# Layer 1 attention: new step table for the shared PSUM bank, and a new order of the mask and query work in the GpSimd `prepare`

A Trainium2 kernel in raw Bass, reviewed for correctness before it was run.

## The reference

~~~python
import numpy as np
import jax
import jax.numpy as jnp
def _softmax(x, axis=-1):
    return jax.nn.softmax(x, axis=axis)
def _gelu(x):
    return jax.nn.gelu(x, approximate=True)
def _silu(x):
    return jax.nn.silu(x)
def _sigmoid(x):
    return jax.nn.sigmoid(x)
def _layernorm(x, axis=-1, eps=1e-05):
    m = jnp.mean(x, axis=axis, keepdims=True)
    v = jnp.var(x, axis=axis, keepdims=True)
    return (x - m) / jnp.sqrt(v + eps)
def _scatter_add(tgt, idx, src, axis=0):
    return tgt.at[idx].add(src)
def _segment_sum(src, seg, n):
    return jax.ops.segment_sum(src, seg, n)
kernel_name = 'mk_flamingo_gated_d2_seqx_r8_271824'
def setup_inputs(seed: int=0):
    np.random.seed(seed)
    _w = jnp.asarray
    def _rec_inputs():
        import jax
        import jax.numpy as jnp
        _rk = jax.random.key(seed)
        x = -0.0002928 + 1 * jax.random.normal(jax.random.fold_in(_rk, 1), (32, 56, 128), jnp.float32)
        _lenS = 56 - jax.random.randint(jax.random.fold_in(_rk, 7), (32,), 0, max(1, 56 // 4) + 1, jnp.int32)
        _lenS2 = 1500 - jax.random.randint(jax.random.fold_in(_rk, 8), (32,), 0, max(1, 1500 // 4) + 1, jnp.int32)
        _ctx_1024P = jax.random.normal(jax.random.fold_in(_rk, 11), (32, 16, 128), jnp.float32)
        _ctx_1024c = jax.random.dirichlet(jax.random.fold_in(_rk, 511), 0.3 * jnp.ones((16,), jnp.float32), (32, 1500))
        _ctx_1024t = jnp.einsum('bsk,bkd->bsd', _ctx_1024c, _ctx_1024P)
        _ctx_1024t = _ctx_1024t * jax.lax.rsqrt(jnp.mean(jnp.square(_ctx_1024t)) + 1e-12) * 0.953939
        ctx_1024 = -1.39393e-06 + 0.999914 * (_ctx_1024t + 0.3 * jax.random.normal(jax.random.fold_in(_rk, 611), (32, 1500, 128), jnp.float32))
        _validS = jnp.arange(56)[None, :] < _lenS[:, None]
        _validS2 = jnp.arange(1500)[None, :] < _lenS2[:, None]
        _causal = jnp.tril(jnp.ones((56, 56), dtype=bool))
        mask_BxSxS2_bk1 = jnp.broadcast_to(_validS2[:, None, :], (32, 56, 1500))
        _g = jax.random.normal(jax.random.fold_in(_rk, 9001), (2, 2), jnp.float32)
        _g = jnp.sign(_g) * jnp.maximum(jnp.abs(_g), 1.0) + (_g == 0) * 1.0
        g_xattn = _g[0]
        g_ffn = _g[1]
        return (x, ctx_1024, mask_BxSxS2_bk1, g_xattn, g_ffn)
    x, ctx_1024, mask_BxSxS2_bk1, g_xattn, g_ffn = _rec_inputs()
    def _L0_xattn_setup():
        import jax, jax.numpy as jnp
        import numpy as np
        import math
        DIM = 128
        H = 16
        HD = DIM // H // 2
        DEPTH = 4
        LAMBDA_INIT = 0.8 - 0.6 * math.exp(-0.3 * DEPTH)
        SCALE = HD ** (-0.5)
        EPS = 1e-05
        def _sdpa(q, k, v):
            scores = jnp.einsum('bhqd,bhkd->bhqk', q * SCALE, k)
            p = jax.nn.softmax(scores, axis=-1)
            return jnp.einsum('bhqk,bhkd->bhqd', p, v)
        key = jax.random.key(seed)
        ks = jax.random.split(key, 12)
        B, Nq, Nk = (2, 256, 256)
        s = DIM ** (-0.5)
        return {'query': jax.random.normal(ks[0], (B, Nq, DIM), jnp.float32), 'key_': jax.random.normal(ks[1], (B, Nk, DIM), jnp.float32), 'value': jax.random.normal(ks[2], (B, Nk, DIM), jnp.float32), 'Wq': jax.random.normal(ks[3], (DIM, DIM), jnp.float32) * s, 'Wk': jax.random.normal(ks[4], (DIM, DIM), jnp.float32) * s, 'Wv': jax.random.normal(ks[5], (DIM, DIM), jnp.float32) * s, 'Wp': jax.random.normal(ks[6], (DIM, DIM), jnp.float32) * s, 'bp': jnp.zeros((DIM,), jnp.float32), 'lq1': jax.random.normal(ks[7], (HD,), jnp.float32) * 0.1, 'lk1': jax.random.normal(ks[8], (HD,), jnp.float32) * 0.1, 'lq2': jax.random.normal(ks[9], (HD,), jnp.float32) * 0.1, 'lk2': jax.random.normal(ks[10], (HD,), jnp.float32) * 0.1, 'subln_w': jnp.ones((2 * HD,), jnp.float32)}
    _L0_xattn_all = _L0_xattn_setup()
    _L0_xattn_in = {k: v for k, v in _L0_xattn_all.items() if k in ('Wq', 'Wk', 'Wv', 'Wp', 'bp', 'lq1', 'lk1', 'lq2', 'lk2', 'subln_w')}
    del _L0_xattn_all
    def _L0_ffn_setup():
        import jax, jax.numpy as jnp
        import numpy as np
        QMAX = 127.0
        def _quant_dequant(w):
            scale = jnp.max(jnp.abs(w), axis=-1, keepdims=True) / QMAX
            scale = jnp.maximum(scale, 1e-08)
            q = jnp.clip(jnp.round(w / scale), -QMAX, QMAX)
            return q * scale
        key = jax.random.key(seed)
        ks = jax.random.split(key, 7)
        B, S, D, F, E, NS = (2, 256, 128, 256, 8, 1)
        std = 1.0 / np.sqrt(D)
        x = jax.random.normal(ks[0], (B, S, D), dtype=jnp.float32)
        router_w = _quant_dequant(jax.random.normal(ks[1], (E, D), dtype=jnp.float32) * std)
        router_b = jnp.zeros((E,), dtype=jnp.float32)
        w_up = _quant_dequant(jax.random.normal(ks[2], (E, F, D), dtype=jnp.float32) * std)
        w_down = _quant_dequant(jax.random.normal(ks[3], (E, D, F), dtype=jnp.float32) / np.sqrt(F))
        shared_w_up = _quant_dequant(jax.random.normal(ks[4], (NS, F, D), dtype=jnp.float32) * std)
        shared_w_down = _quant_dequant(jax.random.normal(ks[5], (NS, D, F), dtype=jnp.float32) / np.sqrt(F))
        return {'x': x, 'router_w': router_w, 'router_b': router_b, 'w_up': w_up, 'w_down': w_down, 'shared_w_up': shared_w_up, 'shared_w_down': shared_w_down}
    _L0_ffn_all = _L0_ffn_setup()
    _L0_ffn_in = {k: v for k, v in _L0_ffn_all.items() if k in ('router_w', 'router_b', 'w_up', 'w_down', 'shared_w_up', 'shared_w_down')}
    del _L0_ffn_all
    def _L1_xattn_setup():
        import jax, jax.numpy as jnp
        import numpy as np
        B, S, D, H = (2, 256, 128, 16)
        HD = D // H
        def _split_heads(x):
            b, s, _ = x.shape
            return x.reshape(b, s, H, HD).transpose(0, 2, 1, 3)
        key = jax.random.key(seed)
        ks = jax.random.split(key, 12)
        scale = 1.0 / np.sqrt(D)
        inp = {'query': jax.random.normal(ks[0], (B, S, D), jnp.float32), 'key': jax.random.normal(ks[1], (B, S, D), jnp.float32), 'value': jax.random.normal(ks[2], (B, S, D), jnp.float32), 'mask': jnp.broadcast_to(jnp.triu(jnp.ones((S, S), jnp.bool_), k=1), (B, S, S)), 'Wq': jax.random.normal(ks[3], (D, D), jnp.float32) * scale, 'bq': jnp.zeros((D,), jnp.float32), 'Wk': jax.random.normal(ks[4], (D, D), jnp.float32) * scale, 'bk': jnp.zeros((D,), jnp.float32), 'Wv': jax.random.normal(ks[5], (D, D), jnp.float32) * scale, 'bv': jnp.zeros((D,), jnp.float32), 'Wo': jax.random.normal(ks[6], (D, D), jnp.float32) * scale, 'bo': jnp.zeros((D,), jnp.float32)}
        return inp
    _L1_xattn_all = _L1_xattn_setup()
    _L1_xattn_in = {k: v for k, v in _L1_xattn_all.items() if k in ('Wq', 'bq', 'Wk', 'bk', 'Wv', 'bv', 'Wo', 'bo')}
    del _L1_xattn_all
    def _L1_ffn_setup():
        import jax, jax.numpy as jnp
        import numpy as np
        TOP_K = 2
        key = jax.random.key(seed)
        k1, k2, k3, k4 = jax.random.split(key, 4)
        B, T, D, H, E = (2, 256, 128, 256, 8)
        x = jax.random.normal(k1, (B, T, D), dtype=jnp.float32)
        w12 = jax.random.normal(k2, (E, 2 * H, D), dtype=jnp.float32) * D ** (-0.5)
        w3 = jax.random.normal(k3, (E, D, H), dtype=jnp.float32) * H ** (-0.5)
        gate_w = jax.random.normal(k4, (E, D), dtype=jnp.float32) * D ** (-0.5)
        return {'x': x, 'w12': w12, 'w3': w3, 'gate_w': gate_w}
    _L1_ffn_all = _L1_ffn_setup()
    _L1_ffn_in = {k: v for k, v in _L1_ffn_all.items() if k in ('w12', 'w3', 'gate_w')}
    del _L1_ffn_all
    return {'x': x, 'ctx_1024': ctx_1024, 'mask_BxSxS2_bk1': mask_BxSxS2_bk1, 'g_xattn': g_xattn, 'g_ffn': g_ffn, 'L0_xattn_Wq': _L0_xattn_in['Wq'], 'L0_xattn_Wk': _L0_xattn_in['Wk'], 'L0_xattn_Wv': _L0_xattn_in['Wv'], 'L0_xattn_Wp': _L0_xattn_in['Wp'], 'L0_xattn_bp': _L0_xattn_in['bp'], 'L0_xattn_lq1': _L0_xattn_in['lq1'], 'L0_xattn_lk1': _L0_xattn_in['lk1'], 'L0_xattn_lq2': _L0_xattn_in['lq2'], 'L0_xattn_lk2': _L0_xattn_in['lk2'], 'L0_xattn_subln_w': _L0_xattn_in['subln_w'], 'L0_ffn_router_w': _L0_ffn_in['router_w'], 'L0_ffn_router_b': _L0_ffn_in['router_b'], 'L0_ffn_w_up': _L0_ffn_in['w_up'], 'L0_ffn_w_down': _L0_ffn_in['w_down'], 'L0_ffn_shared_w_up': _L0_ffn_in['shared_w_up'], 'L0_ffn_shared_w_down': _L0_ffn_in['shared_w_down'], 'L1_xattn_Wq': _L1_xattn_in['Wq'], 'L1_xattn_bq': _L1_xattn_in['bq'], 'L1_xattn_Wk': _L1_xattn_in['Wk'], 'L1_xattn_bk': _L1_xattn_in['bk'], 'L1_xattn_Wv': _L1_xattn_in['Wv'], 'L1_xattn_bv': _L1_xattn_in['bv'], 'L1_xattn_Wo': _L1_xattn_in['Wo'], 'L1_xattn_bo': _L1_xattn_in['bo'], 'L1_ffn_w12': _L1_ffn_in['w12'], 'L1_ffn_w3': _L1_ffn_in['w3'], 'L1_ffn_gate_w': _L1_ffn_in['gate_w']}
def reference(x, ctx_1024, mask_BxSxS2_bk1, g_xattn, g_ffn, L0_xattn_Wq, L0_xattn_Wk, L0_xattn_Wv, L0_xattn_Wp, L0_xattn_bp, L0_xattn_lq1, L0_xattn_lk1, L0_xattn_lq2, L0_xattn_lk2, L0_xattn_subln_w, L0_ffn_router_w, L0_ffn_router_b, L0_ffn_w_up, L0_ffn_w_down, L0_ffn_shared_w_up, L0_ffn_shared_w_down, L1_xattn_Wq, L1_xattn_bq, L1_xattn_Wk, L1_xattn_bk, L1_xattn_Wv, L1_xattn_bv, L1_xattn_Wo, L1_xattn_bo, L1_ffn_w12, L1_ffn_w3, L1_ffn_gate_w):
    import jax
    import jax.numpy as jnp
    def _L0_xattn_ref(query, key_, value, Wq, Wk, Wv, Wp, bp, lq1, lk1, lq2, lk2, subln_w):
        import jax, jax.numpy as jnp
        import numpy as np
        import math
        DIM = 128
        H = 16
        HD = DIM // H // 2
        DEPTH = 4
        LAMBDA_INIT = 0.8 - 0.6 * math.exp(-0.3 * DEPTH)
        SCALE = HD ** (-0.5)
        EPS = 1e-05
        def _sdpa(q, k, v):
            scores = jnp.einsum('bhqd,bhkd->bhqk', q * SCALE, k)
            p = jax.nn.softmax(scores, axis=-1)
            return jnp.einsum('bhqk,bhkd->bhqd', p, v)
        B, Nq, C = query.shape
        Nk = key_.shape[1]
        q = (query @ Wq.T).reshape(B, Nq, 2 * H, HD).transpose(0, 2, 1, 3)
        k = (key_ @ Wk.T).reshape(B, Nk, 2 * H, HD).transpose(0, 2, 1, 3)
        v = (value @ Wv.T).reshape(B, Nk, H, 2 * HD).transpose(0, 2, 1, 3)
        q1, q2 = (q[:, :H], q[:, H:])
        k1, k2 = (k[:, :H], k[:, H:])
        a1 = _sdpa(q1, k1, v)
        a2 = _sdpa(q2, k2, v)
        lam1 = jnp.exp(jnp.sum(lq1 * lk1))
        lam2 = jnp.exp(jnp.sum(lq2 * lk2))
        lam = lam1 - lam2 + LAMBDA_INIT
        attn = a1 - lam * a2
        attn = attn.transpose(0, 2, 1, 3)
        attn = attn * jax.lax.rsqrt(jnp.mean(attn * attn, axis=-1, keepdims=True) + EPS)
        attn = attn * subln_w
        attn = attn * (1.0 - LAMBDA_INIT)
        attn = attn.reshape(B, Nq, C)
        return attn @ Wp.T + bp
    def _L0_ffn_ref(x, router_w, router_b, w_up, w_down, shared_w_up, shared_w_down):
        import jax, jax.numpy as jnp
        import numpy as np
        QMAX = 127.0
        def _quant_dequant(w):
            scale = jnp.max(jnp.abs(w), axis=-1, keepdims=True) / QMAX
            scale = jnp.maximum(scale, 1e-08)
            q = jnp.clip(jnp.round(w / scale), -QMAX, QMAX)
            return q * scale
        B, S, D = x.shape
        E = router_w.shape[0]
        TOPK = 2
        xt = x.reshape(-1, D)
        logits = xt @ router_w.T + router_b
        probs = jax.nn.softmax(logits, axis=-1)
        top_vals, top_idx = jax.lax.top_k(probs, TOPK)
        top_vals = top_vals / jnp.sum(top_vals, axis=-1, keepdims=True)
        combine = jnp.sum(jax.nn.one_hot(top_idx, E, dtype=xt.dtype) * top_vals[..., None], axis=1)
        h = jnp.einsum('td,efd->tef', xt, w_up)
        y = jnp.einsum('tef,edf->ted', jax.nn.silu(h), w_down)
        out = jnp.einsum('ted,te->td', y, combine)
        hs = jnp.einsum('td,sfd->tsf', xt, shared_w_up)
        out = out + jnp.einsum('tsf,sdf->td', jax.nn.silu(hs), shared_w_down)
        return out.reshape(B, S, D)
    def _L1_xattn_ref(query, key, value, mask, Wq, bq, Wk, bk, Wv, bv, Wo, bo):
        import jax, jax.numpy as jnp
        import numpy as np
        B, S, D, H = (2, 256, 128, 16)
        HD = D // H
        def _split_heads(x):
            b, s, _ = x.shape
            return x.reshape(b, s, H, HD).transpose(0, 2, 1, 3)
        q = _split_heads(query @ Wq.T + bq)
        k = _split_heads(key @ Wk.T + bk)
        v = _split_heads(value @ Wv.T + bv)
        scores = jnp.einsum('bhqd,bhkd->bhqk', q, k) / jnp.sqrt(jnp.float32(HD))
        scores = jnp.where(mask[:, None, :, :], jnp.finfo(scores.dtype).min, scores)
        attn = jax.nn.softmax(scores, axis=-1)
        ctx = jnp.einsum('bhqk,bhkd->bhqd', attn, v)
        merged = ctx.transpose(0, 2, 1, 3).reshape(query.shape[0], -1, D)
        out = merged @ Wo.T + bo
        return out
    def _L1_ffn_ref(x, w12, w3, gate_w):
        import jax, jax.numpy as jnp
        import numpy as np
        TOP_K = 2
        E = gate_w.shape[0]
        H = w3.shape[-1]
        scores = jnp.einsum('btd,ed->bte', x, gate_w)
        topk_scores, topk_idx = jax.lax.top_k(scores, TOP_K)
        topk_probs = jax.nn.softmax(topk_scores, axis=-1)
        total_probs = jnp.sum(jax.nn.one_hot(topk_idx, E, dtype=topk_probs.dtype) * topk_probs[..., None], axis=-2)
        h12 = jnp.einsum('btd,ehd->bteh', x, w12)
        h1, h2 = (h12[..., :H], h12[..., H:])
        hidden = jax.nn.silu(h1) * h2
        expert_out = jnp.einsum('bteh,edh->bted', hidden, w3)
        y = jnp.sum(total_probs[..., None] * expert_out, axis=-2)
        return y
    x = x + jnp.tanh(g_xattn[0]) * _L0_xattn_ref(_layernorm(x, axis=-1), ctx_1024, ctx_1024, L0_xattn_Wq, L0_xattn_Wk, L0_xattn_Wv, L0_xattn_Wp, L0_xattn_bp, L0_xattn_lq1, L0_xattn_lk1, L0_xattn_lq2, L0_xattn_lk2, L0_xattn_subln_w)
    x = x + jnp.tanh(g_ffn[0]) * _L0_ffn_ref(_layernorm(x, axis=-1), L0_ffn_router_w, L0_ffn_router_b, L0_ffn_w_up, L0_ffn_w_down, L0_ffn_shared_w_up, L0_ffn_shared_w_down)
    x = x + jnp.tanh(g_xattn[1]) * _L1_xattn_ref(_layernorm(x, axis=-1), ctx_1024, ctx_1024, mask_BxSxS2_bk1, L1_xattn_Wq, L1_xattn_bq, L1_xattn_Wk, L1_xattn_bk, L1_xattn_Wv, L1_xattn_bv, L1_xattn_Wo, L1_xattn_bo)
    x = x + jnp.tanh(g_ffn[1]) * _L1_ffn_ref(_layernorm(x, axis=-1), L1_ffn_w12, L1_ffn_w3, L1_ffn_gate_w)
    return x
_drawn_inputs = setup_inputs
def setup_inputs(seed=0):
    import zlib
    import numpy as np
    out = dict(_drawn_inputs(seed))
    spreads = {'g_ffn': (-1.0, 0.591),
     'L0_xattn_bp': (0.0, 0.1),
     'L0_xattn_subln_w': (1.0, 0.2),
     'L0_ffn_router_b': (0.0, 0.1),
     'L1_xattn_bq': (0.0, 0.1),
     'L1_xattn_bk': (0.0, 0.8),
     'L1_xattn_bv': (0.0, 0.1),
     'L1_xattn_bo': (0.0, 0.1)}
    factors = {'L0_xattn_lq2': 3.038, 'L0_xattn_lk2': 3.038}
    for name, (base, spread) in spreads.items():
        noise = np.random.default_rng([zlib.crc32(name.encode()), seed]).standard_normal(out[name].shape)
        drawn = base * np.exp(spread * noise) if base else spread * noise
        out[name] = jnp.asarray(drawn.astype(out[name].dtype))
    for name, factor in factors.items():
        out[name] = (out[name] * factor).astype(out[name].dtype)
    return out
~~~

## The kernel before

This version passed the check below.

Parts that the change does not touch are left out, as marked.

~~~python
import math
from contextlib import ExitStack
import numpy as np
import concourse.bass as bass
from concourse import mybir
F32 = mybir.dt.float32
F16 = mybir.dt.float16
U8 = mybir.dt.uint8
ALU = mybir.AluOpType
ACT = mybir.ActivationFunctionType
AX = mybir.AxisListType
B, SQ, D, SK = 32, 56, 128, 1500
TOKENS = B * SQ
TT = 2 * SQ
NTT = TOKENS // TT
CH = 4
NCH = NTT // CH
CW = CH * TT
VH, VD = 16, 8
KT = 125
NKT = SK // KT
THIRD = 4
NTHIRD = NKT // THIRD
TK = THIRD * KT
NE = 8
FF = 256
EPS = 1e-5
LAMBDA_INIT = 0.8 - 0.6 * math.exp(-0.3 * 4)
QK_UP = 64.0
EXP_SCALE = 1.0 / (QK_UP * QK_UP)
BIG = 32768.0
SLOTS = 3
class Layer:
    def __init__(self, name, heads, hd, group_dims, masked):
# ... lines 35 to 38 left out
        self.group_heads = group_dims // hd
        self.group_cols = self.group_heads * SQ
        self.masked = masked
        self.mask_rows = SQ if masked else 0
# ... lines 43 to 52 left out
L1 = Layer("L1", 16, 8, 16, True)
def at_least(eng, sem, value):
    if isinstance(value, int) and value <= 0:
        return
    eng.wait_ge(sem, value)
def build(nc, a, out):
    ctx = ExitStack()
    with ctx:
        def sb(name, shape, dt=F32):
            return ctx.enter_context(nc.sbuf_tensor(name, shape, dt))
        def sem(name):
            return ctx.enter_context(nc.semaphore(name))
        score_ps = [ctx.enter_context(nc.psum_tensor(f"score_ps{i}", [128, 2, 512], F32)) for i in range(2)]
        max_ps = [ctx.enter_context(nc.psum_tensor(f"max_ps{i}", [128, 512], F32)) for i in range(2)]
        acc_ps = ctx.enter_context(nc.psum_tensor("acc_ps", [128, 512], F32))
        spare_ps = ctx.enter_context(nc.psum_tensor("spare_ps", [128, 512], F32))
        bank = [score_ps[0][:, 0, :], score_ps[0][:, 1, :], score_ps[1][:, 0, :], score_ps[1][:, 1, :],
                max_ps[0][:, :], max_ps[1][:, :], acc_ps[:, :], spare_ps[:, :]]
        X = sb("X", [TT, NTT, D])
# ... lines 72 to 78 left out
        small = {n: sb(n, s) for n, s in (
            ("WqT0", [128, D]), ("WkT0", [128, D]), ("WvT0", [128, D]), ("WpT0", [128, D]),
            ("WqT1", [128, D]), ("WkT1", [128, D]), ("WvT1", [128, D]), ("WpT1", [128, D]),
            ("bp0", [TT, D]), ("bp1", [TT, D]), ("bq1", [TT, D]), ("bv1", [SQ, D]), ("bk1", [128, 1]),
            ("subln", [128, 1]), ("headsel0", [3 * L0.group_dims, L0.group_heads]), ("headsel1", [3 * L1.group_dims, L1.group_heads]),
            ("routerT0", [128, NE]), ("routerT1", [128, NE]), ("router_b", [TT, NE]), ("desc", [TT, NE]))}
        ks_words = L1.groups * SK
        kstack = [sb(f"kstack{i}", [128, ks_words], F16) for i in range(SLOTS)]
        qstack = [sb(f"qstack{i}", [128, L0.cols], F16) for i in range(SLOTS)]
        vext = [sb(f"vext{i}", [KT, NKT, VH // 2, 32]) for i in range(SLOTS)]
        probs = [sb(f"probs{i}", [KT, 2 * 896]) for i in range(2)]
        ctx_in = sb("ctx_in", [KT, NKT, D])
        ctxT = sb("ctxT", [128, SK])
        khl = sb("khl", [128, 2, SK], F16)
        qh = sb("qh", [128, TOKENS], F16)
        ql = sb("ql", [128, TOKENS], F16)
        qrows = sb("qrows", [128, L1.groups, SQ], F16)
        mask_in = sb("mask_in", [SQ, SK], U8)
        mask_big = sb("mask_big", [SQ, SK], F16)
# ... lines 98 to 128 left out
        with nc.Block() as block:
            @block.sync
            def _(sp):
                for dst, src in loads:
                    sp.dma_start(dst, src).then_inc(s_in, 16)
            @block.gpsimd
            def _(pool):
                for i in range(SLOTS):
                    nc.gpsimd.memset(vext[i][:, :, :, :], 0.0).then_inc(s_set, 1)
                pool.wait_ge(s_set, SLOTS)
                for i in range(SLOTS):
                    for h in range(2):
                        nc.gpsimd.memset(vext[i][:, :, :, 16 * h + VD:16 * h + VD + 1], 1.0)
                nc.gpsimd.memset(neg_half[:, :], -0.5)
            @block.vector
            def _(dve):
                link = chain(dve, sem("setup_chain"))
                dve.wait_ge(s_in, 16 * len(loads))
                link(nc.vector.tensor_tensor(lam_t[:, 0:4], lam[:, 0:4], lam[:, 4:8], ALU.mult))
                link(nc.vector.tensor_tensor(lam_t[:, 4:8], lam[:, 8:12], lam[:, 12:16], ALU.mult))
                nc.vector.reduce_sum(lam_s[:, 0:2], lam_t[:, :].rearrange("p (a b) -> p a b", a=2), AX.X).then_inc(s_tanh, 1)
                dve.wait_ge(s_tanh, 3)
                link(nc.vector.tensor_tensor(lam_s[:, 4:5], lam_s[:, 3:4], lam_s[:, 2:3], ALU.subtract))
                link(nc.vector.tensor_scalar(lam_s[:, 5:6], lam_s[:, 4:5], -LAMBDA_INIT, None, ALU.add))
                link(nc.vector.tensor_scalar(small["WpT0"][:, :], small["WpT0"][:, :], small["subln"][:, :],
                                             1.0 - LAMBDA_INIT, ALU.mult, ALU.mult))
                for i in range(2):
                    link(nc.vector.tensor_scalar(small[f"WpT{i}"][:, :], small[f"WpT{i}"][:, :], tg[:, i:i + 1], None, ALU.mult))
                    link(nc.vector.tensor_scalar(small[f"bp{i}"][:, :], small[f"bp{i}"][:, :], tg[0:TT, i:i + 1], None, ALU.mult))
                    link(nc.vector.tensor_scalar(small[f"WkT{i}"][:, :], small[f"WkT{i}"][:, :], QK_UP, None, ALU.mult))
                link(nc.vector.tensor_scalar(small["bk1"][:, :], small["bk1"][:, :], QK_UP, None, ALU.mult))
            @block.scalar
            def _(act):
# ... lines 162 to 164 left out
        q_dram = nc.dram_tensor("q_parts", (2, D, TOKENS), F16).ap()
        k_dram = nc.dram_tensor("k_parts", (2, D, SK), F16).ap()
        T = dict(nc=nc, a=a, q_dram=q_dram, k_dram=k_dram, sem=sem, bank=bank, score_ps=score_ps, max_ps=max_ps, acc_ps=acc_ps, spare_ps=spare_ps,
                 X=X, XnT=XnT, attnT=attnT, ident=ident, neg_half=neg_half, tg=tg, small=small, kstack=kstack,
                 qstack=qstack, vext=vext, probs=probs, ctx_in=ctx_in, ctxT=ctxT, khl=khl, qh=qh, ql=ql,
                 qrows=qrows, mask_in=mask_in, mask_big=mask_big, out_sb=out_sb, max_part=max_part,
                 neg_max=neg_max, max_rows=max_rows, turned=turned, rden=rden, heads_out=heads_out, attn=attn, attn_sq=attn_sq,
                 rms=rms, attn_n=attn_n, neg_lam=lam_s[:, 5:6], keep=keep, sb=sb, ctx=ctx)
# ... lines 173 to 205 left out
def normalise(T, tag, layer):
# ... lines 207 to 217 left out
    s_qn = sem(tag + "_queries_projected")
    s_qs = sem(tag + "_queries_scaled")
    s_qt = sem(tag + "_queries_transposed")
    s_qh = sem(tag + "_query_high_ready")
# ... lines 222 to 226 left out
    MT = 4
    with nc.Block() as block:
# ... lines 229 to 242 left out
        def _(dve):
            link = chain(dve, sem(tag + "_chain"))
            def wide(v):
                return v.unsqueeze(2).to_broadcast([TT, CH, D])
            def first(c):
                x = X[:, CH * c:CH * c + CH, :]
                s = [st[:, k, CH * c:CH * c + CH] for k in range(6)]
                link(nc.vector.reduce_sum(s[0], x, AX.X))
                link(nc.vector.tensor_scalar(s[1], s[0], 1.0 / D, None, ALU.mult))
                link(nc.vector.tensor_tensor(xn[:, CH * c:CH * c + CH, :], x, wide(s[1]), ALU.subtract))
                xm = xn[:, CH * c:CH * c + CH, :]
                link(nc.vector.tensor_tensor(xsq[:, :, :], xm, xm, ALU.mult))
                link(nc.vector.reduce_sum(s[2], xsq[:, :, :], AX.X))
                nc.vector.tensor_scalar(s[3], s[2], 1.0 / D, EPS, ALU.mult, ALU.add).then_inc(s_var, 1)
            def second(c):
                dve.wait_ge(s_rstd, c + 1)
                xm = xn[:, CH * c:CH * c + CH, :]
                nc.vector.tensor_tensor(xm, xm, wide(st[:, 4, CH * c:CH * c + CH]), ALU.mult).then_inc(s_xn, 1)
            for c in range(NCH):
                first(c)
# ... lines 263 to 267 left out
            if layer == 1:
                dve.wait_ge(s_mask, 16 * (NTT // MT))
                link(nc.vector.tensor_reduce(keep[:, :], mask_row[:, 0:NTT * SK].rearrange("p (t k) -> p t k", t=NTT),
                                             AX.X, ALU.min))
                link(nc.vector.tensor_scalar(keep[:, :], keep[:, :], -head_scale, head_scale, ALU.mult, ALU.add))
                for c in range(NCH):
                    dve.wait_ge(s_qn, c + 1)
                    dst = xn[:, CH * c:CH * c + CH, :]
                    ps = bank[4 + c][0:TT, :].rearrange("p (t d) -> p t d", t=CH)
                    bq = small["bq1"][:, :].unsqueeze(1).to_broadcast([TT, CH, D])
                    link(nc.vector.tensor_tensor(dst, ps, bq, ALU.add))
                    nc.vector.tensor_tensor(dst, dst, wide(keep[:, CH * c:CH * c + CH]), ALU.mult).then_inc(s_qs, 1)
            for c in range(NCH):
                dve.wait_ge(s_qh, c + 1)
                nc.vector.tensor_tensor(T["ql"][:, CW * c:CW * c + CW], bank[c][:, 0:CW],
                                        T["qh"][:, CW * c:CW * c + CW], ALU.subtract).then_inc(s_ql, 1)
        @block.gpsimd
        def _(pool):
            for c in range(NCH):
                pool.wait_ge(s_var, c + 1)
                nc.gpsimd.tensor_tensor(st[:, 4, CH * c:CH * c + CH], st[:, 3, CH * c:CH * c + CH],
                                        T["neg_half"][0:TT, 0:CH], ALU.pow).then_inc(s_rstd, 1)
        @block.tensor
        def _(pe):
# ... lines 292 to 305 left out
            for c in range(NCH):
                pe.wait_ge(s_qs, c + 1)
                for t in range(CH):
                    last = nc.tensor.transpose(bank[c][:, TT * t:TT * t + TT], xn[:, CH * c + t, :], ident[0:TT, 0:TT])
                last.then_inc(s_qt, 1)
        @block.scalar
        def _(act):
# ... lines 313 to 317 left out
            if layer == 0:
                for c in range(NCH):
                    act.wait_ge(s_qn, c + 1)
                    nc.scalar.activation(xn[:, CH * c:CH * c + CH, :].rearrange("p t d -> p (t d)"), bank[4 + c][0:TT, :],
                                         ACT.Copy, scale=head_scale).then_inc(s_qs, 1)
            for c in range(NCH):
                act.wait_ge(s_qt, c + 1)
                nc.scalar.activation(T["qh"][:, CW * c:CW * c + CW], bank[c][:, 0:CW], ACT.Copy).then_inc(s_qh, 1)
def attend(T, L):
    nc, a, sem, ident, small = T["nc"], T["a"], T["sem"], T["ident"], T["small"]
    score_ps, max_ps, acc_ps, spare_ps = T["score_ps"], T["max_ps"], T["acc_ps"], T["spare_ps"]
    probs, ctx_in, ctxT, khl, vext = T["probs"], T["ctx_in"], T["ctxT"], T["khl"], T["vext"]
    qrows, mask_in, mask_big, out_sb = T["qrows"], T["mask_in"], T["mask_big"], T["out_sb"]
    max_part, neg_max, max_rows = T["max_part"], T["neg_max"], T["max_rows"]
    turned, rden, heads_out, attn, attn_sq, rms, attn_n = (T[k] for k in ("turned", "rden", "heads_out", "attn", "attn_sq", "rms", "attn_n"))
    layer = 0 if L is L0 else 1
    GD, NG, GC, H = L.group_dims, L.groups, L.group_cols, L.halves
    kstack = [T["kstack"][i][:, 0:NG * SK].rearrange("p (g k) -> p g k", g=NG) for i in range(SLOTS)]
    qstack = [T["qstack"][i][:, 0:L.cols].rearrange("p (g c) -> p g c", g=NG) for i in range(SLOTS)]
    Wk, Wv = small[f"WkT{layer}"], small[f"WvT{layer}"]
    R = L.rows
    S = L.heads // VH
    s_const = sem(L.name + "_constant_rows")
    s_ctx = sem(L.name + "_context_loaded")
    s_mask = sem(L.name + "_mask_loaded")
    s_big = sem(L.name + "_mask_scaled")
    s_ks = [sem(f"{L.name}_kstack_filled{i}") for i in range(SLOTS)]
    s_qr = sem(L.name + "_query_rows_loaded")
    s_kd = sem(L.name + "_keys_stored")
    s_mrow = [sem(f"{L.name}_maximum_rows_filled{i}") for i in range(SLOTS)]
    s_ctxT = sem(L.name + "_ctxT_ready")
    s_kh = sem(L.name + "_key_high_ready")
    s_kl = sem(L.name + "_key_low_ready")
    s_v = sem(L.name + "_values_ready")
    s_qs = sem(L.name + "_qstack_ready")
    s_ready = sem(L.name + "_spare_filled")
    s_turned = sem(L.name + "_turned_output_ready")
    s_rden = sem(L.name + "_reciprocals_ready")
    s_at = sem(L.name + "_attnT_ready")
    s_scores = sem(L.name + "_scores_ready")
    s_exp = sem(L.name + "_probs_ready")
    s_av = sem(L.name + "_weighted_values_done")
    s_piece = sem(L.name + "_max_scores_ready")
    s_red = sem(L.name + "_max_reduced")
    s_neg = sem(L.name + "_negative_max_ready")
    s_mr = sem(L.name + "_max_split")
    s_os = sem(L.name + "_output_copied")
    s_attn = sem(L.name + "_attention_normalised")
    CONST = 16 * SLOTS * NG * (2 if L.masked else 1)
    K_INC = 16 * (3 * NTHIRD + 1 if L.masked else 3 * NG)
    Q_INC = 16 * 3
    M_INC = 32
    LAST = NKT - 1
    prep = [("T", 0), ("K", 0), ("T", 1), ("K", 1), ("T", 2), ("K", 2), ("V", 0), ("V", 1), ("V", 2)]
    if L is L0:
        where = {("T", 0): (0, 0), ("K", 0): (1, 0), ("F", 0): (1, 1), ("T", 1): (2, 0), ("F", 1): (2, 1), ("K", 1): (3, 0),
                 ("T", 2): (4, 0), ("K", 2): (5, 0), ("V", 0): (6, 0), ("V", 1): (7, 0), ("V", 2): (8, 0), ("A", 0): (9, 0),
                 ("M", 0): (9, 1)}
    else:
        where = {("T", 0): (0, 0), ("K", 0): (0, 1), ("T", 1): (1, 0), ("K", 1): (2, 0), ("T", 2): (2, 1), ("K", 2): (3, 1),
                 ("F", 0): (4, 1), ("F", 1): (5, 1), ("V", 0): (6, 1), ("V", 1): (7, 1), ("A", 0): (8, 1), ("V", 2): (9, 0),
                 ("M", 0): (9, 1)}
    per_step = L.pieces // NKT
    AHEAD = 3
    early = AHEAD * per_step
    turnaround = [("F", i) for i in range(L.uses_f)] + [("A", 0)]
    def spare_uses(has_f, has_m, has_p):
        uses = (prep if has_p else []) + (turnaround if has_f else []) + ([("M", 0)] if has_m else [])
        return sorted(uses, key=lambda u: where[u])
    FULL = len(spare_uses(True, True, True))
    PROLOGUE = 2 * len(prep) + 1
    FIRST = PROLOGUE + len(prep) + 1
    LOOPS = (B - 5) // SLOTS
    class At:
        def __init__(self, j, c):
            self.j, self.c = j, c
            self.n = j * SLOTS + c
            self.slot = c % SLOTS
            self.turn = j + c // SLOTS
        def plus(self, d):
            return At(self.j, self.c + d)
    def iterations(eng, body, prologue=None, epilogue=None):
        if prologue:
            prologue()
        body(At(0, 0), PROLOGUE, spare_uses(False, True, True), False, True, True)
        with eng.Fori(0, LOOPS) as j:
            for c in range(1, 1 + SLOTS):
                at = At(j, c)
                body(at, (at.n - 1) * FULL + FIRST, spare_uses(True, True, True), True, True, True)
        before = FIRST + SLOTS * LOOPS * FULL
        for n in range(SLOTS * LOOPS + 1, B):
            has_m, has_p = n + 1 < B, n + 2 < B
            uses = spare_uses(True, has_m, has_p)
            body(At(0, n), before, uses, True, has_m, has_p)
            before += len(uses)
        if epilogue:
            epilogue(before)
    def copied_out(at, kind, i):
        p = at.plus(2)
        return {"T": (s_ctxT, NTHIRD * p.n + i + 1), "K": (s_kl, NTHIRD * p.n + i + 1),
                "V": (s_v, NTHIRD * p.n + i + 1), "M": (s_mr, at.n + 2),
                "F": (s_turned, (at.n - 1) * L.uses_f + i + 1), "A": (s_at, at.n)}[kind]
    def at_step(uses, base, t, side):
        return [(kind, i, base + k) for k, (kind, i) in enumerate(uses) if where[kind, i] == (t, side)]
    def searched(at, t, k):
        if k >= per_step:
            return []
        d, p = (1, early + t * per_step + k) if t < NKT - AHEAD else (2, (t - NKT + AHEAD) * per_step + k)
        return [] if isinstance(at.n, int) and at.n + d >= B else [(at.plus(d), p)]
    with nc.Block() as block:
        @block.sync
        def _(sp):
            for i in range(SLOTS):
                for g in range(NG):
                    sp.dma_start(kstack[i][R - 2:R, g, :], a["ones_rows"]).then_inc(s_const, 16)
                if L.masked:
                    for g in range(NG):
                        sp.dma_start(qstack[i][3 * GD:3 * GD + SQ, g, :], a["big_ident"]).then_inc(s_const, 16)
            sp.wait_ge(s_const, CONST)
            def load(at):
                sp.dma_start(ctx_in[:, :, :],
                             a["ctx"][bass.ds(at.n, 1), :, :].rearrange("b (p t) d -> (b p) t d", t=NKT)).then_inc(s_ctx, 16)
                if L.masked:
                    at_least(sp, s_big, at.n)
                    sp.dma_start(mask_in[:, :], a["mask"][bass.ds(at.n * SQ, SQ), :]).then_inc(s_mask, 16)
            def load_q(at):
                at_least(sp, s_qs, at.n)
                apart(sp)
                for row, part in ((0, 0), (GD, 1), (2 * GD, 0)):
                    sp.dma_start(qrows[row:row + GD, 0:NG, :],
                                 T["q_dram"][part, :, bass.ds(at.n * SQ, SQ)].rearrange("(g r) q -> r g q", g=NG)).then_inc(s_qr, 16)
            def fill_k(at):
                sp.wait_ge(s_kl, NTHIRD * (at.n + 1))
                for g in range(NG):
                    for row, part in ((0, 0), (GD, 0), (2 * GD, 1)):
                        sp.dma_start(kstack[at.slot][row:row + GD, g, :],
                                     khl[GD * g:GD * g + GD, part, :]).then_inc(s_ks[at.slot], 16)
            def fill_mask(at):
                sp.wait_ge(s_big, at.n + 1)
                sp.dma_start(kstack[at.slot][3 * GD:3 * GD + SQ, :, :],
                             mask_big[:, :].unsqueeze(1).to_broadcast([SQ, NG, SK])).then_inc(s_ks[at.slot], 16)
            def fill_k_third(at, i):
                sp.wait_ge(s_kl, NTHIRD * at.n + i + 1)
# ... lines 461 to 463 left out
                sp.wait_ge(s_kd, 16 * (NTHIRD * at.n + i + 1))
                for row, part in ((0, 0), (GD, 0), (2 * GD, 1)):
                    sp.dma_start(kstack[at.slot][row:row + GD, :, k],
                                 T["k_dram"][part, :, k].rearrange("(g r) k -> r g k", g=NG)).then_inc(s_ks[at.slot], 16)
            def fill_m(at):
                sp.wait_ge(s_mr, at.n + 1)
                for part in range(2):
                    row = L.score_rows + part
                    sp.dma_start(T["qstack"][at.slot][row:row + 1, 0:L.cols],
                                 max_rows[0:L.pair_tiles, part, :]).then_inc(s_mrow[at.slot], 16)
            def fill(at, after):
                if L.masked:
                    fill_mask(at)
                    for i in range(NTHIRD - 1):
                        fill_k_third(at, i)
                sp.wait_ge(s_ctxT, NTHIRD * (at.n + 1))
                if after:
                    load(at.plus(1))
                if L.masked:
                    fill_k_third(at, NTHIRD - 1)
                else:
                    fill_k(at)
                if after:
                    load_q(at.plus(1))
            def prologue():
                load(At(0, 0))
                load_q(At(0, 0))
                for n in range(2):
                    fill(At(0, n), True)
                fill_m(At(0, 0))
            def body(at, base, uses, has_f, has_m, has_p):
                if has_p:
                    fill(at.plus(2), not (isinstance(at.n, int) and at.n + 3 >= B))
                if has_m:
                    fill_m(at.plus(1))
            iterations(sp, body, prologue)
        s_chain = sem(L.name + "_normalisation_chain")
        s_high = sem(L.name + "_max_high_ready")
        LINKS = 2 * S + (8 if L is L0 else 0)
        def turned_view(x, h):
            return turned[:, :, 0:256 * S].rearrange("q i (s a j e) -> q i s a j e", s=S, a=2, j=4)[:, :, x, h, :, :]
        @block.gpsimd
        def _(pool):
            sel = small[f"headsel{layer}"]
            def prepare(at):
                prev = at.plus(-1)
                pool.wait_ge(s_qr, Q_INC * (at.n + 1))
                at_least(pool, s_scores, (at.n - 2) * NKT * H)
                nc.gpsimd.tensor_tensor(
                    qstack[at.slot][0:3 * GD, :, :].rearrange("r g (h q) -> r g h q", q=SQ),
                    qrows[0:3 * GD, 0:NG, :].unsqueeze(2).to_broadcast([3 * GD, NG, L.group_heads, SQ]),
                    sel[:, :].unsqueeze(1).unsqueeze(3).to_broadcast([3 * GD, NG, L.group_heads, SQ]), ALU.mult).then_inc(s_qs, 1)
                if L.masked:
                    pool.wait_ge(s_mask, 16 * (at.n + 1))
                    if not (isinstance(at.n, int) and at.n == 0):
                        pool.wait_ge(s_ks[prev.slot], K_INC * (prev.turn + 1))
                    apart(pool)
                    nc.gpsimd.tensor_scalar(mask_big[:, :].rearrange("q (t p) -> q t p", t=NKT),
                                            mask_in[:, :].rearrange("q (p t) -> q t p", t=NKT),
                                            -BIG, None, ALU.mult).then_inc(s_big, 1)
            def finish(n):
                count = [0]
                def link(instruction):
                    count[0] += 1
                    instruction.then_inc(s_chain, 1)
                    pool.wait_ge(s_chain, (n - 1) * LINKS + count[0])
                pool.wait_ge(s_rden, n * 2)
                for h in range(2):
                    for x in range(S):
                        ins = nc.gpsimd.tensor_tensor(
                            heads_out[:, x, :, :].rearrange("q (i j a) d -> q i j a d", i=2, a=2)[:, :, :, h, :],
                            turned_view(x, h)[:, :, :, 16 * h:16 * h + VD],
                            rden[:, h, 0:2 * S, :].rearrange("q (i s) j -> q i s j", i=2)[:, :, x, :].unsqueeze(3).to_broadcast([SQ, 2, 4, VD]),
                            ALU.mult)
                        link(ins)
                if L is L0:
                    apart(pool)
                    link(nc.gpsimd.tensor_scalar(attn[:, :, :], heads_out[:, 1, :, :], T["neg_lam"], None, ALU.mult))
                    link(nc.gpsimd.tensor_tensor(attn[:, :, :], attn[:, :, :], heads_out[:, 0, :, :], ALU.add))
                    link(nc.gpsimd.tensor_tensor(attn_sq[:, :, :], attn[:, :, :], attn[:, :, :], ALU.mult))
                    for w in (4, 2, 1):
                        link(nc.gpsimd.tensor_tensor(attn_sq[:, :, 0:w], attn_sq[:, :, 0:w], attn_sq[:, :, w:2 * w], ALU.add))
                    apart(pool)
                    link(nc.gpsimd.tensor_scalar(rms[:, 0, :], attn_sq[:, :, 0], 1.0 / VD, EPS, ALU.mult, ALU.add))
                    link(nc.gpsimd.tensor_tensor(rms[:, 1, :], rms[:, 0, :], T["neg_half"][0:SQ, 0:VH], ALU.pow))
                    nc.gpsimd.tensor_tensor(attn_n[:, :, :], attn[:, :, :], rms[:, 1, :].unsqueeze(2).to_broadcast([SQ, VH, VD]),
                                            ALU.mult).then_inc(s_attn, 1)
                else:
                    nc.gpsimd.tensor_tensor(attn_n[:, :, :].rearrange("q h d -> q (h d)"),
                                            heads_out[:, 0, :, :].rearrange("q h d -> q (h d)"),
                                            small["bv1"][:, :], ALU.add).then_inc(s_attn, 1)
            def body(at, base, uses, has_f, has_m, has_p):
                if has_p:
                    prepare(at.plus(2))
                if has_f:
                    finish(at.n)
            iterations(pool, body, lambda: (prepare(At(0, 0)), prepare(At(0, 1))), lambda before: finish(B))
        @block.tensor
        def _(pe):
            pe.wait_ge(s_const, CONST)
            def use(at, kind, i, before):
                if before:
                    pe.wait_ge(*copied_out(*before))
                p = at.plus(2)
                if kind == "T":
                    if i == 0:
# ... lines 570 to 595 left out
            def search(at, p):
                u, third = p // NTHIRD, p % NTHIRD
                g = u * TT // GC
                if p == 0:
                    pe.wait_ge(s_ks[at.slot], K_INC * (at.turn + 1))
                    pe.wait_ge(s_qs, at.n + 1)
                at_least(pe, s_red, at.n * L.pieces + p - 1)
                nc.tensor.matmul(max_ps[p % 2][0:TT, 0:TK], T["qstack"][at.slot][0:L.score_rows, TT * u:TT * u + TT],
                                 kstack[at.slot][0:L.score_rows, g, TK * third:TK * third + TK],
                                 start=True, stop=True).then_inc(s_piece, 1)
            def scores(at, t, h):
                number = (at.n * NKT + t) * H + h
                at_least(pe, s_exp, number - 1)
                if t == 0 and h == 0:
                    pe.wait_ge(s_mrow[at.slot], M_INC * (at.turn + 1))
                buf = score_ps[number_parity(t, h)]
                for k in range(L.half_groups):
                    g = h * L.half_groups + k
                    per_bank = L.half_groups // 2
                    o = (k % per_bank) * GC
                    last = nc.tensor.matmul(buf[0:KT, k // per_bank, o:o + GC], kstack[at.slot][0:R, g, KT * t:KT * t + KT],
                                            qstack[at.slot][0:R, g, :], start=True, stop=True)
                last.then_inc(s_scores, 1)
            def number_parity(t, h):
                return (t * H + h) % 2
            def weigh(at, t, i):
                if i == 0:
                    pe.wait_ge(s_exp, (at.n * NKT + t + 1) * H)
                    if t == 0:
                        at_least(pe, s_os, at.n)
                        pe.wait_ge(s_v, NTHIRD * (at.n + 1))
                for j in range(4):
                    u = 4 * i + j
                    moving = probs[t % 2][:, 0:S * 896].rearrange("k (s c) -> k s c", s=S)[:, :, TT * u:TT * u + TT]
                    last = nc.tensor.matmul(
                        acc_ps[32 * j:32 * j + 32, TT * S * i:TT * S * (i + 1)].rearrange("p (s c) -> p s c", s=S),
                        vext[at.slot][:, t, u, :], moving, start=(t == 0 and i == 0), stop=(t == LAST),
                        skip_group_check=True)
                if i == 1:
# ... lines 635 to 646 left out
            def body(at, base, uses, has_f, has_m, has_p):
# ... lines 648 to 653 left out
                def step_search(t, k):
                    for ahead, p in searched(at, t, k):
                        search(ahead, p)
                for t in range(NKT):
                    step_uses(t, 0)
                    for h in range(H):
# ... lines 660 to 678 left out
        def _(act):
            def drain(at, kind, i, number):
# ... lines 681 to 686 left out
                if kind == "K":
                    if i == 0 and not (isinstance(p.n, int) and p.n == 0):
                        prev = p.plus(-1)
                        act.wait_ge(s_ks[prev.slot], K_INC * (prev.turn + 1))
                    if L is L0:
                        nc.scalar.activation(khl[:, 0, TK * i:TK * i + TK], spare_ps[:, 0:TK], ACT.Copy).then_inc(s_kh, 1)
# ... lines 693 to 695 left out
                if kind == "V":
                    nc.scalar.activation(
                        vext[p.slot][:, THIRD * i:THIRD * i + THIRD, :, :].rearrange("k t u (a e) -> k t (u a) e", a=2)[:, :, :, 0:VD],
                        spare_ps[0:KT, :].rearrange("k (t h d) -> k t h d", t=THIRD, d=VD), ACT.Copy).then_inc(s_v, 1)
                if kind == "F":
# ... lines 701 to 705 left out
            def exps(at, t, h):
                number = (at.n * NKT + t) * H + h
                act.wait_ge(s_scores, number + 1)
                if h == 0:
                    at_least(act, s_av, at.n * NKT + t - 1)
                nc.scalar.activation(probs[t % 2][:, 896 * h:896 * h + 896].rearrange("k (b c) -> k b c", b=2),
                                     score_ps[(t * H + h) % 2][0:KT, :, 0:448], ACT.Exp, scale=EXP_SCALE).then_inc(s_exp, 1)
            def copy_output(n):
                act.wait_ge(s_av, n * NKT)
                nc.scalar.activation(out_sb[:, 0:L.o_cols], acc_ps[:, 0:L.o_cols], ACT.Copy).then_inc(s_os, 1)
            def prologue():
# ... lines 717 to 721 left out
            def body(at, base, uses, has_f, has_m, has_p):
                for t in range(NKT):
                    for kind, i, number in at_step(uses, base, t, 0):
                        drain(at, kind, i, number)
# ... lines 726 to 737 left out
        def _(dve):
            def drain(at, kind, i, number):
# ... lines 740 to 751 left out
                if kind == "M":
                    m = at.plus(1)
                    high, low = max_rows[0:L.pair_tiles, 0, :], max_rows[0:L.pair_tiles, 1, :]
                    nc.vector.tensor_scalar(high, spare_ps[0:L.pair_tiles, 0:TT], 1.0 / BIG, None, ALU.mult).then_inc(s_high, 1)
                    dve.wait_ge(s_high, m.n + 1)
                    nc.vector.scalar_tensor_tensor(low, high, -BIG, spare_ps[0:L.pair_tiles, 0:TT],
                                                   ALU.mult, ALU.add).then_inc(s_mr, 1)
            def reciprocals(n):
                dve.wait_ge(s_turned, n * L.uses_f)
# ... lines 761 to 764 left out
            def reduce_piece(at, p):
                if p == 0:
                    at_least(dve, s_neg, at.n)
                dve.wait_ge(s_piece, at.n * L.pieces + p + 1)
                nc.vector.reduce_max(max_part[:, p // NTHIRD, p % NTHIRD:p % NTHIRD + 1], max_ps[p % 2][0:TT, 0:TK],
# ... lines 770 to 785 left out
            def body(at, base, uses, has_f, has_m, has_p):
                for t in range(NKT):
                    for kind, i, number in at_step(uses, base, t, 0):
                        drain(at, kind, i, number)
                    for k in range(H + 2):
                        if k == H:
                            for kind, i, number in at_step(uses, base, t, 1):
                                drain(at, kind, i, number)
                            if t == where["F", 1][0] + 1 and has_f:
                                reciprocals(at.n)
                        for ahead, p in searched(at, t, k):
                            reduce_piece(ahead, p)
            iterations(dve, body, prologue, lambda before: reciprocals(B))
def project(T, layer):
# ... lines 800 to 802 left out
    with nc.Block() as block:
# ... lines 804 to 812 left out
        def _(dve):
            for c in range(NCH):
                x = X[:, CH * c:CH * c + CH, :]
                nc.vector.tensor_tensor(x, x, small[f"bp{layer}"][:, :].unsqueeze(1).to_broadcast([TT, CH, D]), ALU.add).then_inc(s_x, 1)
            for c in range(NCH):
                x = X[:, CH * c:CH * c + CH, :]
# ... lines 819 to 821 left out
def feed_forward(T, layer):
    nc, a, sem, bank, X, XnT, small = T["nc"], T["a"], T["sem"], T["bank"], T["X"], T["XnT"], T["small"]
    NX = NE + 1 if layer == 0 else NE
    UP = FF * (1 if layer == 0 else 2)
    NF = FF // 128
    gated = layer == 1
    UB = 2 if gated else 3
    DB = 2 if gated else 3
    HS = 4 if gated else 6
# ... lines 831 to 854 left out
    with nc.Block() as block:
# ... lines 856 to 919 left out
        def _(dve):
# ... lines 921 to 949 left out
            def take(c, e):
# ... lines 951 to 954 left out
                nc.vector.tensor_tensor(tmp[e % DB][:, :, :],
                                        bank[4 + e % DB - (0 if gated else 1)][0:TT, :].rearrange("p (t d) -> p t d", t=CH),
                                        w, ALU.mult).then_inc(s_tmp, 1)
            def chunk(c):
                for e in range(NX):
                    if gated:
                        for f in range(NF):
# ... lines 962 to 966 left out
                            nc.vector.tensor_tensor(hidden[u % HS][:, :], bank[2 * (u % UB) + 1][:, 0:CW], gate[u % 2][:, :],
                                                    ALU.mult).then_inc(s_hid, 1)
                    if e:
                        take(c, e - 1)
# ... lines 971 to 977 left out
        @block.gpsimd
        def _(pool):
            nc.gpsimd.memset(total[:, :, :], 0.0).then_inc(s_zero, 1)
            pool.wait_ge(s_zero, 1)
            def chunk(c):
                for e in range(NX):
                    number = c * NX + e
                    pool.wait_ge(s_tmp, number + 1)
                    at_least(pool, s_acc, number)
                    apart(pool)
                    k = total[:, bass.ds(c * CH, CH), :]
                    nc.gpsimd.tensor_tensor(k, k, tmp[e % DB][:, :, :], ALU.add).then_inc(s_acc, 1)
            steps(pool, chunk)
def kernel(**inputs):
# ... lines 992 to 994 left out
    arrays = {
# ... lines 996 to 1008 left out
        **{f"headsel{i}": np.tile(np.arange(L.group_dims)[:, None] // L.hd == np.arange(L.group_heads), (3, 1)).astype(np.float32)
           for i, L in enumerate((L0, L1))},
        "ones_rows": np.repeat(np.array([[BIG], [1.0]], np.float16), SK, axis=1),
        "big_ident": np.tile(np.eye(SQ) * BIG, L1.group_heads).astype(np.float16),
# ... lines 1013 to 1016 left out
    for name, array in arrays.items():
        array = np.ascontiguousarray(array)
        feeds[f"in_{name}"] = array
        aps[name] = nc.dram_tensor(f"in_{name}", array.shape, mybir.dt.from_np(array.dtype), kind="ExternalInput").ap()
    out = nc.dram_tensor("result", (TOKENS, D), F32, kind="ExternalOutput").ap()
# ... lines 1022 to 1025 left out
~~~

## The change

The change tunes the masked attention layer's software pipeline. The `where` table respaces the uses of `spare_ps`, so that all three value projections come before the attention transpose and the second output transpose moves half a step earlier. In `prepare`, GpSimd now scales the mask into `mask_big` before it builds `qstack`. The mask DMA and the next mask load can then start without waiting for query rows or for an older item's scores.

~~~diff
--- before.py
+++ after.py
@@ -373,10 +373,10 @@
         where = {("T", 0): (0, 0), ("K", 0): (1, 0), ("F", 0): (1, 1), ("T", 1): (2, 0), ("F", 1): (2, 1), ("K", 1): (3, 0),
                  ("T", 2): (4, 0), ("K", 2): (5, 0), ("V", 0): (6, 0), ("V", 1): (7, 0), ("V", 2): (8, 0), ("A", 0): (9, 0),
                  ("M", 0): (9, 1)}
     else:
-        where = {("T", 0): (0, 0), ("K", 0): (0, 1), ("T", 1): (1, 0), ("K", 1): (2, 0), ("T", 2): (2, 1), ("K", 2): (3, 1),
-                 ("F", 0): (4, 1), ("F", 1): (5, 1), ("V", 0): (6, 1), ("V", 1): (7, 1), ("A", 0): (8, 1), ("V", 2): (9, 0),
+        where = {("T", 0): (0, 0), ("K", 0): (0, 1), ("T", 1): (1, 1), ("K", 1): (2, 0), ("T", 2): (3, 0), ("K", 2): (3, 1),
+                 ("F", 0): (4, 1), ("F", 1): (5, 0), ("V", 0): (6, 0), ("V", 1): (6, 1), ("V", 2): (7, 1), ("A", 0): (8, 1),
                  ("M", 0): (9, 1)}
     per_step = L.pieces // NKT
     AHEAD = 3
     early = AHEAD * per_step
@@ -506,22 +506,22 @@
         def _(pool):
             sel = small[f"headsel{layer}"]
             def prepare(at):
                 prev = at.plus(-1)
-                pool.wait_ge(s_qr, Q_INC * (at.n + 1))
-                at_least(pool, s_scores, (at.n - 2) * NKT * H)
-                nc.gpsimd.tensor_tensor(
-                    qstack[at.slot][0:3 * GD, :, :].rearrange("r g (h q) -> r g h q", q=SQ),
-                    qrows[0:3 * GD, 0:NG, :].unsqueeze(2).to_broadcast([3 * GD, NG, L.group_heads, SQ]),
-                    sel[:, :].unsqueeze(1).unsqueeze(3).to_broadcast([3 * GD, NG, L.group_heads, SQ]), ALU.mult).then_inc(s_qs, 1)
                 if L.masked:
                     pool.wait_ge(s_mask, 16 * (at.n + 1))
                     if not (isinstance(at.n, int) and at.n == 0):
                         pool.wait_ge(s_ks[prev.slot], K_INC * (prev.turn + 1))
                     apart(pool)
                     nc.gpsimd.tensor_scalar(mask_big[:, :].rearrange("q (t p) -> q t p", t=NKT),
                                             mask_in[:, :].rearrange("q (p t) -> q t p", t=NKT),
                                             -BIG, None, ALU.mult).then_inc(s_big, 1)
+                pool.wait_ge(s_qr, Q_INC * (at.n + 1))
+                at_least(pool, s_scores, (at.n - 2) * NKT * H)
+                nc.gpsimd.tensor_tensor(
+                    qstack[at.slot][0:3 * GD, :, :].rearrange("r g (h q) -> r g h q", q=SQ),
+                    qrows[0:3 * GD, 0:NG, :].unsqueeze(2).to_broadcast([3 * GD, NG, L.group_heads, SQ]),
+                    sel[:, :].unsqueeze(1).unsqueeze(3).to_broadcast([3 * GD, NG, L.group_heads, SQ]), ALU.mult).then_inc(s_qs, 1)
             def finish(n):
                 count = [0]
                 def link(instruction):
                     count[0] += 1
~~~

## The check

The check is the build for the chip, then a run in the instruction-level simulator with its race detector on. The run must end, and the outputs must be finite and agree with the reference within bounds. The ways it can end:

A. it passes
B. a data race: two accesses to the same memory (SBUF, PSUM or DRAM) that nothing orders, a PSUM bank conflict among them
C. a semaphore race: a wait that different increments can meet, or an increment or clear that is not ordered with a wait and can change what the wait sees
D. deadlock or hang: instructions wait on each other for ever, whether the build finds the cycle, the simulator stops, or the run times out
E. NaN or inf turns up in an output or on the way
F. wrong values: finite, but they differ from the reference by more than the check allows
G. a read of memory that was never written or still holds another tile's data, or an access out of bounds
H. the build refuses the kernel: no space, an operand or instruction that the hardware rules do not allow, or a check of the builder such as low-precision accumulation
I. the chip stops the program with an error

## The review, before the run

**Reordered `prepare`: ring reuse of `kstack` (least trust).** `fill_mask(n)` writes `kstack[at.slot][3 * GD:3 * GD + SQ, :, :]`, which is rows 48..103 over all 1500 keys. Its only wait is `sp.wait_ge(s_big, at.n + 1)`. With `SLOTS = 3` that slot last held item n-3, and `scores` on TensorE reads it as `kstack[at.slot][0:R, g, ...]`. So `s_big` = n+1 has to imply that item n-3's scores are finished.

In the old order it did. GpSimd passed `at_least(pool, s_scores, (at.n - 2) * NKT * H)` first, and the increment of `s_big` came later in the same program. In the new order the mask `tensor_scalar` and its increment come before that wait. The `s_scores` wait now guards only the `qstack` write.

Other paths that might still order the DMA, for n = 3 (slot 0, last read by item 0; H = 1 because 896 columns fit one half):
- Pool waits `s_mask` >= 64. `load(3)` is issued inside `fill(2)` after the last T of item 2, at step (3,0) of body 0.
- Pool waits for `s_ks[2]` to be full. `fill(2)` needs K 2 of item 2, at step (3,1) of body 0.
- The previous `prepare(2)` has a scores bound of 0, and body 0 has no `finish`. In steady state the preceding `finish(n-3)` only covers item n-4.
- SP order: `fill_m(1)` precedes `fill(3)` and waits `s_mr` >= 2. That is M at (9,1) of body 0.

The latest ordered point is therefore step 9 of body 0. Item 0's scores for t = 10 and 11 still have to read rows 48..103 of slot 0. The old wait demanded `s_scores` >= 12; now nothing does. The mask DMA of item 3 is unordered against those matmul reads, and it also overlaps them in time. The same happens for every later n. The PE loop body is partly hidden, but scores would have to run two full steps ahead for M to cover t = 11. `at_least(pe, s_exp, number - 1)` and the `s_mrow` wait of the next item make that implausible.

**K rows of the same slot.** `fill_k_third(n, i)` waits `s_kl` for item n, whose K matmuls run in body n-2. They follow item n-3's scores in TensorE order. Safe.

**`qstack`.** Its write still follows `s_scores` >= 12(n-2) and `s_qr`. Safe.

**`mask_big` and `mask_in`.** The `mask_big` rewrite still waits for the whole previous fill through `s_ks[prev.slot]`. The `mask_in` reload still waits `s_big`. Safe.

**Deadlock.** `prepare(n)` needs `fill(n-1)` complete and `load_q(n)`, which needs `s_qs` >= n from `prepare(n-1)`. `fill(n-1)` needs `s_big` >= n, also from `prepare(n-1)`. All dependences point backwards, prologue included.

**Counts.** `K_INC` is 160 for ten DMAs. The early mask increment of 16 comes after every wait on the previous threshold has been met. `s_big` and `s_qs` each still rise once per item.

**New `where` table.** It keeps 13 distinct places. The sorted order is T0 K0 T1 K1 T2 K2 F0 F1 V0 V1 V2 A0 M0. Each use still waits `copied_out` of the one before, and all engines derive the order from the same table. `reciprocals` follows F1 at step 6 and A0 stays at (8,1), after `finish`. V2 moves to (7,1), well after the last read of the old `vext` slot. Safe.

**Layer 0.** It is not masked and its table is untouched, so the reorder changes nothing there.

**Numerics, shapes, dtypes.** Operands are unchanged. If the race were not reported, item n's mask would replace item n-3's on its last key tiles, which risks wrong values.

A 4%, B 87%, C 2%, D 2%, E 0.5%, F 3.5%, G 0.5%, H 0.3%, I 0.2%

Forecast: B.

## The result

The version failed with a data race.

~~~text
RaceCondition: Single-core race (core 0)
WRITE(kstack0) without proper synchronization with prior op READ(kstack0) which is PE instruction #8118, but this WRITE is only synchronized with PE instructions through #8112. The current op is SDMA packets on HWDGE queue of SP (qSPDynamicHW) engines 0,1,2,3,4,5,6,7,8,9,10,11,12,13 (#752 on engine 0).
Prior Instruction I-8943 :  PE Matmult wait:S[L1_probs_ready]>=9 out=[dt.float32@score_ps0_set:[[1024, 125], [1, 112]]] in=[dt.float16@qstack0_set:[[1792, 106], [1, 112]], dt.float16@kstack0_set+1250:[[12000, 106], [1, 125]]] start_tensor_calc=True stop_tensor_calc=True tile_size=(128, 128) tile_position=(0, 0) 
Current Instruction I-8107 :  SP DMACopy wait:S[L1_mask_scaled]>=R[SP_tmp_8104] out=[dt.float16@kstack0_set+576000:[[12000, 56], [1500, 8], [1, 1500]]] in=[dt.float16@mask_big_set:[[1500, 56], [0, 8], [1, 1500]]] queue=qSPDynamicHW mode=Copy oob_is_err=True cce_op=AluOpType.bypass single_packet=False ant_dge_precooked=False  update:S[L1_kstack_filled0]+=16
~~~

## The repair

A later version passed the same check. Against the failing version:

~~~diff
--- before.py
+++ after.py
@@ -447,18 +447,19 @@
                     sp.dma_start(qrows[row:row + GD, 0:NG, :],
                                  T["q_dram"][part, :, bass.ds(at.n * SQ, SQ)].rearrange("(g r) q -> r g q", g=NG)).then_inc(s_qr, 16)
             def fill_k(at):
                 sp.wait_ge(s_kl, NTHIRD * (at.n + 1))
                 for g in range(NG):
                     for row, part in ((0, 0), (GD, 0), (2 * GD, 1)):
                         sp.dma_start(kstack[at.slot][row:row + GD, g, :],
                                      khl[GD * g:GD * g + GD, part, :]).then_inc(s_ks[at.slot], 16)
             def fill_mask(at):
+                at_least(sp, s_scores, (at.n - 2) * NKT * H)
                 sp.wait_ge(s_big, at.n + 1)
                 sp.dma_start(kstack[at.slot][3 * GD:3 * GD + SQ, :, :],
                              mask_big[:, :].unsqueeze(1).to_broadcast([SQ, NG, SK])).then_inc(s_ks[at.slot], 16)
             def fill_k_third(at, i):
                 sp.wait_ge(s_kl, NTHIRD * at.n + i + 1)
                 apart(sp)
                 k = slice(TK * i, TK * i + TK)
                 sp.dma_start(T["k_dram"][:, :, k].rearrange("a p k -> p a k"), khl[:, :, k]).then_inc(s_kd, 16)
                 sp.wait_ge(s_kd, 16 * (NTHIRD * at.n + i + 1))
~~~

## Why

**The fault.** `fill_mask` writes rows `3 * GD:3 * GD + SQ` of `kstack[at.slot]`, across all keys. The ring has `SLOTS = 3`, so item n's mask overwrites rows that item n-3's score matmuls read through `kstack[at.slot][0:R, g, KT * t:KT * t + KT]`. In the failing version the only wait in `fill_mask` is `sp.wait_ge(s_big, at.n + 1)`.

Before the change that wait also covered the matmuls. GpSimd passed `at_least(pool, s_scores, (at.n - 2) * NKT * H)` first and incremented `s_big` later in the same `prepare`. The change moved the mask `tensor_scalar` and its `then_inc(s_big, 1)` above the `s_scores` wait. From then on that wait guarded only the `qstack` product, and the order that the mask DMA had borrowed from it was gone.

**Reading the message.**
- The write starts at `kstack0_set+576000`. With a row step of 12000 this is row 48, which is 3 × 16. It covers 56 rows, 8 groups and 1500 keys, so it is `fill_mask` on slot 0.
- Its wait value is a register, so it was issued inside the `Fori`. There, `c = 1` fills slot 0, and on the first trip that is item 3.
- The read has a constant wait, `S[L1_probs_ready]>=9`, so it lies outside the loop. It starts at `kstack0_set+1250`, which is 125 × 10. With `at_least(pe, s_exp, number - 1)` and H = 1, the number is 10: item 0, t = 10, group 0, 106 rows.
- The old wait for item 3 was (3 − 2) × 12 × 1 = 12 score steps, which includes t = 10 and t = 11.

The message says the write is ordered after TensorE only through #8112, six instructions short of this read. That agrees with `fill_m` of item 1, which SP issues just before `fill` of item 3. It waits for `s_mr`, and that depends on the use `("M", 0)` at (9, 1). Part of TensorE's body is left out, so #8112 cannot be tied to that use for certain.

**The repair.** One line at the head of `fill_mask` does it: `at_least(sp, s_scores, (at.n - 2) * NKT * H)`. SP now waits itself until items 0 to n-3 have finished their scores. The increment sits on the last matmul of each step, so the full count means that every read of the old slot is complete. For items 0 to 2 the bound is not positive and `at_least` emits nothing, which is right because no earlier item of this layer has used the slot.

This cures the hazard and does not merely silence the check. It adds no cycle: item n-3's scores need mask, key and maximum fills that SP issued earlier.

**What the repair leaves alone.** The new `where` table stays as it is in the repaired version, and so does the new order in `prepare`. That version passes, so neither needs undoing once the DMA has its own wait.

**Not settled.** The report shows one unordered pair. It does not show whether bytes were overwritten in time to change a score. The same gap for later items follows from the code but was not reported.

## On a chip

It could do harm: item 3's mask could land in `kstack0` while item 0's last score matmuls still have to read it, which would give wrong attention weights where the two items' masks differ, with no error. The Trainium skill's "Trainium Architecture — The Big Picture" says engines synchronise only through semaphores and calls unsynchronised concurrent access to the same memory a real hazard. Whether the DMA would in fact arrive early enough is not shown.

## The review in hindsight

The review was right in letter and in cause. The deciding step was to ask what `s_big` still implied after the move: "The `s_scores` wait now guards only the `qstack` write." It then looked for any other path that orders the DMA, and found M at (9,1) of item 0's body to be the latest. It predicted that t = 10 and 11 remained exposed. The tool paired item 0's t = 10 read of slot 0 with a write that starts at row 48 of that slot.

One statement went further than the evidence: the write "also overlaps them in time". Nothing visible in the code gives the times, and the report speaks only of missing synchronisation. The forecast did not need that claim.

## What to carry to other kernels

When instructions on one engine are reordered, list every semaphore whose increment moves above a wait. For each, ask which consumers on other engines relied on that wait indirectly. For a DMA that refills a ring slot, check that its waits cover the completion of the slot's last readers, item n minus the number of slots, directly or through a chain of waits, as well as its own source data, and where it gets the first order merely from a producer that happened to wait for it, check that this order survives the reordering. To test a suspected gap, find the latest point that any remaining path still orders and compare it with the last read of the old contents.
